# Multi-level token embedding, linear attention and a top-4 mixture of experts

A Trainium2 kernel in raw Bass, and a series of changes to it. Each change is traced through the code, then its result is given.

The kernel gathers three levels of token features, projects them into `h_all`, applies linear attention over eight batches and adds the result back. The scalar and vector engines split each normalised row into fp16 high and low parts in one of four `rowb` slots, with four ones, the gate weights and a row number, and Pool scatters the rows into `xs` grouped by chosen expert. `store_pads` places pad rows behind each expert's rows. In the expert loop the sync engine loads row tiles through transposing DMAs into `Ct` and their weights into `Gw`, the tensor engine runs the gated two-layer network, and Pool adds the weighted results into `out` and `acc_odd`. Named semaphores order the engines, and many scratch buffers share the one SBUF tensor `R`.

## The inputs

The reference program's inputs, by name, type and shape:

~~~text
x: float32 [8, 3, 64, 64]
L0_tok_W0: float32 [64, 48]
L0_tok_b0: float32 [64]
L0_tok_W1: float32 [64, 192]
L0_tok_b1: float32 [64]
L0_tok_W2: float32 [64, 768]
L0_tok_b2: float32 [64]
L0_tok_Wf: float32 [192, 192]
L0_tok_bf: float32 [192]
L0_tok_idx0: int32 [4096]
L0_tok_idx1: int32 [1024]
L0_tok_idx2: int32 [256]
L0_attn_W_qkv: float32 [192, 576]
L0_attn_W_out: float32 [192, 192]
L0_attn_b_out: float32 [192]
L0_ffn_norm_scale: float32 [192]
L0_ffn_gate_w: float32 [16, 192]
L0_ffn_gate_b: float32 [16]
L0_ffn_mlp1_w: float32 [16, 768, 192]
L0_ffn_mlp1_b: float32 [16, 768]
L0_ffn_mlp2_w: float32 [16, 192, 384]
L0_ffn_mlp2_b: float32 [16, 192]
~~~

## The kernel

This version passes the check below. Parts that the changes do not touch are left out, as marked.

~~~python
import numpy as np
import concourse.bass as bass
from concourse import mybir
from contextlib import ExitStack
F32 = mybir.dt.float32
F16 = mybir.dt.float16
I32 = mybir.dt.int32
U32 = mybir.dt.uint32
ALU = mybir.AluOpType
ACT = mybir.ActivationFunctionType
AX = mybir.AxisListType
P = 128
NB, NTOK, D = 8, 256, 192
NT = NB * NTOK // P
ROWS = NB * NTOK
D1 = D - P
EMB, GP, CH = 64, 16, 3
HD = 16
NH, NH0 = D // HD, P // HD
HW = HD + 1
ND0 = NH0 * HW
NDW = NH * HW
QW = 2 * P
NE, TOPK, HID = 16, 4, 384
QT = ROWS // P
TILES = ROWS * TOPK // P + NE - 1
STEPS = TILES
RING = 8
CRING = 4
ROWC = D1 + 5
CAP = ROWS + P
HC = HID // P
CW = 2 * P
ROWW = CW + 2 * NE
ONE = 2 * D + D1
BUFS = 4
S1 = 2.0 ** 9
S2 = 2.0 ** 9
SA = 2.0 ** 9
SQ = 2.0 ** 9
LN_EPS, RMS_EPS, ATT_EPS = 1e-5, 1e-5, 1e-6
LIMIT, ALPHA = 7.0, 1.702
SIGMAX = float(1.0 / (1.0 + np.exp(-np.float64(LIMIT * ALPHA))))
MAGIC = 1597463007.0
def build(nc, x0, x1, x2, idx, w0t, w1t, w2t, wft, bcol, wqk, wo, gw, gb, m1a, m1c, m2, sraw,
          c32, c16, p1, p2, pads, out):
    with ExitStack() as ctx:
        def sb(name, shape, dt=F32):
            return ctx.enter_context(nc.sbuf_tensor(name, shape, dt))
        def sem(name):
            return ctx.enter_context(nc.semaphore(name))
        xs = nc.dram_tensor("xs", [NE * CAP + P, ROWW], F32, kind="Internal").ap()
        acc_odd = nc.dram_tensor("acc_odd", [ROWS + P, D], F32, kind="Internal").ap()
        W1s = sb("W1s", [P, NE, 4, 2 * HID], F16)
        W2s = sb("W2s", [P, NE, 2, HC * D], F16)
        C32 = sb("C32", [P, 128 + ND0 + 16 + 2 + NE])
        C16 = sb("C16", [P, 128 * 3 + ND0 + 2 * NE + P], F16)
        srow_raw = sb("srow_raw", [P, 4])
        srow = sb("srow", [P, 3])
        ident, bmask = C32[:, 0:128], C32[:, 128:128 + ND0]
        c0 = 128 + ND0
        iota16, pcol, offcol, capb = (C32[:, c0:c0 + NE], C32[:, c0 + 16:c0 + 17], C32[:, c0 + 17:c0 + 18],
                                      C32[:, c0 + 18:c0 + 18 + NE])
        ident16, ustrict, ones16 = C16[:, 0:128], C16[:, 128:256], C16[:, 256:384]
        den16 = C16[:, 384:384 + ND0]
        base16 = C16[:, 384 + ND0:384 + ND0 + 2 * NE]
        bcol16 = C16[0:ROWC, 384 + ND0 + 2 * NE:384 + ND0 + 2 * NE + P]
        idx_sb = sb("idx_sb", [P, 42 + NT], I32)
        WF0 = sb("WF0", [P, D])
        WF1 = sb("WF1", [D1 + 1, D])
        BC = sb("BC", [P, 2])
        WA = sb("WA", [P, 2 * (QW + 2 * D) + 2 * D])
        WQK = WA[:, 0:2 * (QW + 2 * D)].rearrange("p (k n) -> p k n", k=2)
        WO = WA[:, 2 * (QW + 2 * D):2 * (QW + 2 * D) + 2 * D].rearrange("p (k n) -> p k n", k=2)
        WQK16 = sb("WQK16", [P, 4, QW + 2 * D], F16)
        GW = sb("GW", [P, 2, NE])
        GS = sb("GS", [P, 2, NE])
        GS16 = sb("GS16", [P, 4, NE], F16)
        GB = sb("GB", [P, NE])
        lz = sb("lz", [P, D])
        h_all = sb("h_all", [P, NT, D])
        RW = 11136
        R = sb("R", [P, RW])
# ... lines 84 to 100 left out
        G = 2 * HID
# ... lines 102 to 129 left out
        def raw(e):
            if e < NE - 2:
                return W1r[:, e + 2, 0:G], W1r[0:ROWC, e + 2, G:2 * G], W2r[:, e + 2, :]
            if e == NE - 2:
                a = 2 * 2 * D
                return hw[:, a + 192:a + 192 + G], hw[0:ROWC, a + 192 + G:a + 192 + 2 * G], hw[:, a + 192 + 2 * G:a + 192 + 2 * G + HC * D]
            return G1w, raw_c15, raw_d15
# ... lines 137 to 149 left out
        assert mark[0] <= RW - 2 * ROWS
        rowb = carve([BUFS, 2, ROWW])
        rows = rowb.rearrange("p s t n -> p (s t n)").bitcast(F16).rearrange("p (s t n) -> p s t n", s=BUFS, t=2)
        att, zz = carve([2, D]), carve([2, 2 * NH])
        attT = carve([2, 256])
        tp = carve([2, D])
        g_all = carve([NT, NE])
        tpT = WA[:, 0:768].bitcast(F16).rearrange("p (s c n) -> p s c n", s=2, c=3)
        oh = WA[:, 1024:1280].rearrange("p (s t k e) -> p s t k e", s=2, t=2, k=TOPK)
        mx8, ix8 = carve([2, 8]), carve([2, 8], U32)
        ixf, ew, es = carve([2, TOPK]), carve([2, 2, TOPK]), carve([2])
        ohw = carve([2, TOPK, NE])
        Mx, Mall = carve([NT, NE], F16), carve([NB, NE], F16)
        sl_i = carve([BUFS, 8], I32)
        mark[0] = tail
        cnt_i, cnt, tt_e = carve([NE], I32), carve([6, NE]), carve([6])
        mark[0] = 4 * D
        Ct = carve([CRING, 4, P], F16)
        sg, lin, uu, av = (carve([2, HID]) for _ in range(4))
        ah, al = carve([2, HID], F16), carve([2, HID], F16)
        yv = carve([4, D])
        tab = sb("tab", [1, 2, P], I32)
        prow = sb("prow", [1, NE], I32)
        Gw = carve([RING, NE + 1])
        pairs = [ctx.enter_context(nc.psum_tensor(f"pair{k}", [P, 2, 512], F32)) for k in range(4)]
        bank = [pairs[(k + 1) // 2 % 4][:, (k + 1) % 2, :] for k in range(8)]
        kvb = pairs[1]
        hntb = bank[0][:, 0:384].bitcast(F16)
        tptb = bank[7][:, 0:384].bitcast(F16)
        l1pair = [pairs[3], pairs[2]]
        l0bank = [bank[2], bank[7]]
        s_c = sem("s_consts_loaded"); s_idx = sem("s_idx_loaded"); s_lw = sem("s_level_weights_loaded")
        s_aw = sem("s_attention_weights_loaded")
        s_raw = [sem(f"s_expert_loaded{e}") for e in range(NE)]
        s_dup = sem("s_high_tails_doubled")
        s_sr = sem("s_scales_ready"); s_hi = sem("s_high_parts"); s_lo = sem("s_low_parts");
        s_g2 = sem("s_level2_gathered"); s_g1 = sem("s_level1_gathered"); s_g0 = [sem(f"s_level0_gathered{k}") for k in range(2)]
        s_by = sem("s_by_batch"); s_x = sem("s_level_matmul"); s_xe = sem("s_level_copied_by_vector"); s_xa = sem("s_level_copied_by_scalar")
        s_ms = sem("s_constants_set")
        s_h = sem("s_h_matmul"); s_he = sem("s_h_copied")
        s_dv = sem("s_vector_chain")
        s_hn = sem("s_hn"); s_hh = sem("s_hn_high"); s_hr = sem("s_hn_rows"); s_hnt = sem("s_hn_transposed"); s_hnte = sem("s_hnT_copied")
        s_kv = sem("s_kv"); s_q = sem("s_q"); s_ke = sem("s_k_parts"); s_qe = sem("s_q_parts")
        s_phk = sem("s_phi_k"); s_phq = sem("s_phi_q")
        s_stt = sem("s_state"); s_kvm = sem("s_state_masked"); s_nd = sem("s_num_den"); s_atr = sem("s_att_rows"); s_att_t = sem("s_att_transposed")
        s_att = sem("s_attT_copied"); s_o = sem("s_attention_out"); s_h2 = sem("s_h2")
        s_tp = sem("s_tp"); s_th = sem("s_high_rows"); s_tpt = sem("s_tp_transposed"); s_tpte = sem("s_tpT_copied")
        s_ga = sem("s_gate"); s_row = sem("s_rows_ready")
        s_z = sem("s_zero_rows"); s_zd = sem("s_zeros_stored")
        s_mv = sem("s_second_statistics"); s_rr = sem("s_second_roots")
        s_gs = sem("s_gate_weights_scaled"); s_gc = sem("s_gates_copied"); s_ah = sem("s_attention_weights_high"); s_al = sem("s_attention_weights_low")
        s_nx = sem("s_top_negated"); s_ex = sem("s_top_exp"); s_cb = sem("s_comb_ready")
        s_mr = sem("s_members"); s_ma = sem("s_members_summed"); s_rp = sem("s_rank"); s_ru = sem("s_rank_used"); s_sl = sem("s_slots")
        s_idr = sem("s_row_numbers"); s_sct = [sem(f"s_rows_scattered{k}") for k in range(2)]
        s_cn = sem("s_counts"); s_pr = sem("s_pad_starts"); s_pad = sem("s_pads_stored")
        s_base = sem("s_base"); s_based = sem("s_base_stored")
        s_tabt = sem("s_table_columns"); s_tabp = sem("s_table_row"); s_tab = sem("s_table_ready")
        s_gr = [sem(f"s_tile_loaded{k}") for k in range(RING)]
        s_ct = [sem(f"s_tile_transposed{k}") for k in range(CRING)]; s_l1 = sem("s_hidden"); s_sg = sem("s_sigmoid")
        s_lin = sem("s_linear_clipped"); s_u = sem("s_gated"); s_a = sem("s_a"); s_at = sem("s_a_transposed"); s_ahi = sem("s_a_high"); s_alo = sem("s_a_low")
        s_l2 = sem("s_y"); s_y = sem("s_y_weighted"); s_sc = [sem(f"s_scattered{k}") for k in range(2)]
        s_fin = sem("s_final")
        block = ctx.enter_context(nc.Block())
        def wait(eng, s, v):
            if v > 0:
                eng.wait_ge(s, v)
        NCONST = 3 * 16
        def store_pads(eng, experts):
            eng.wait_ge(s_pr, 1)
            for e in experts:
                a = eng.value_load(prow[0:1, e:e + 1], min_val=0, max_val=NE * CAP - P)
                eng.dma_start(xs[bass.ds(a, P), :], pads).then_inc(s_pad, 16)
        @block.sync
        def _(sp):
            sp.dma_start(idx_sb[:, :], idx).then_inc(s_idx, 16)
            sp.dma_start(C32[:, :], c32).then_inc(s_c, 16)
            sp.dma_start(C16[:, :], c16).then_inc(s_c, 16)
            sp.dma_start(srow_raw[:, :], sraw).then_inc(s_c, 16)
            def load_expert(e):
                a, c, d = raw(e)
                sp.dma_start(a, m1a[e, :, :]).then_inc(s_raw[e], 16)
                sp.dma_start(c[0:D1, :], m1c[e, 0:D1, :]).then_inc(s_raw[e], 16)
                sp.dma_start(c[D1:ROWC, :], m1c[e, D1:ROWC, :]).then_inc(s_raw[e], 16)
                sp.dma_start(d, m2[e, :, :]).then_inc(s_raw[e], 16)
# ... lines 234 to 250 left out
            sp.dma_start(out[ROWS:ROWS + P, :], lz[:, :]).then_inc(s_zd, 16)
            sp.dma_start(xs[NE * CAP:NE * CAP + P, :], pads).then_inc(s_pad, 16)
            ov = out[0:ROWS, :].rearrange("(t p) n -> p t n", p=P)
            for b in range(NB):
# ... lines 255 to 261 left out
            for t in range(STEPS):
                off = sp.value_load(tab[0:1, 1, t:t + 1], min_val=0, max_val=NE * CAP)
                if t >= RING:
                    sp.wait_ge(s_sc[t % 2], 16 * ((t - RING) // 2 + 1))
                sp.dma_start(Gw[:, t % RING, :], xs[bass.ds(off, P), CW:CW + NE + 1]).then_inc(s_gr[t % RING], 16)
                if t >= CRING:
                    sp.wait_ge(s_l1, t - CRING + 1)
                for c in range(4):
                    sp.dma_start(Ct[:, t % CRING, c, :], xs[bass.ds(off, P), D1 * c:D1 * (c + 1)].bitcast(F16),
                                 transpose=True).then_inc(s_ct[t % CRING], 16)
        @block.gpsimd
        def _(po):
            po.memset(lz[:, :], 0.0).then_inc(s_z, 1)
            po.wait_ge(s_z, 1)
            po.memset(CT1[D1:D1 + 1, :], 1.0).then_inc(s_ms, 1)
            po.wait_ge(s_ms, 1)
            po.wait_ge(s_idx, 16)
            def take(dst, src, col, s):
                po.indirect_dma_start(out=dst, out_offset=None, in_=src,
                                      in_offset=bass.IndirectOffsetOnAxis(ap=idx_sb[:, col:col + 1], axis=0)).then_inc(s, 16)
            for j in range(2):
                take(G2w[:, 384 * j:384 * (j + 1)], x2, 40 + j, s_g2)
            for j in range(8):
                take(G1w[:, 96 * j:96 * (j + 1)], x1, 32 + j, s_g1)
            for k in range(2):
                for j in range(16):
                    q = 16 * k + j
                    take(G0w[:, 24 * q:24 * (q + 1)], x0, q, s_g0[k])
            po.wait_ge(s_h, 1)
            po.wait_ge(s_lo, NE)
            po.memset(vx[:, :, :, :], 1.0).then_inc(s_ms, 1)
            po.wait_ge(s_ms, 2)
            po.wait_ge(s_h, NB)
            po.memset(attT[D1:D1 + 1, 1, :], 1.0).then_inc(s_ms, 1)
            po.wait_ge(s_ms, 3)
            po.memset(rows[:, :, :, ONE + 4:2 * CW], 0.0)
            po.memset(rowb[:, :, :, CW + NE + 1:ROWW], 0.0)
            po.memset(rows[:, :, :, ONE:ONE + 4], 1.0).then_inc(s_ms, 1)
            po.wait_ge(s_ms, 4)
            po.memset(Mall[:, 0, :], 0.0).then_inc(s_ma, 1)
            for b in range(NB):
                q = b % BUFS
                po.wait_ge(s_sl, b + 1)
                po.tensor_copy(rowb[:, q, :, CW + NE:CW + NE + 1].bitcast(I32),
                               idx_sb[:, 42 + 2 * b:42 + 2 * b + 2].rearrange("p (t n) -> p t n", n=1)).then_inc(s_idr, 1)
                po.wait_ge(s_idr, b + 1)
                for j in range(2):
                    for k in range(TOPK):
                        n = TOPK * j + k
                        wait(po, s_sct[n % 2], 16 * (4 * b + n // 2))
                        po.indirect_dma_start(out=xs, out_offset=bass.IndirectOffsetOnAxis(ap=sl_i[:, q, n:n + 1], axis=0),
                                              in_=rowb[:, q, j, :], in_offset=None).then_inc(s_sct[n % 2], 16)
            po.wait_ge(s_tab, 1)
            for k in range(2):
                po.wait_ge(s_sct[k], 16 * 4 * NB)
            po.wait_ge(s_zd, 16 * (NT + 2))
            po.wait_ge(s_based, 16 * NB)
            for t in range(STEPS):
                po.wait_ge(s_y, t + 1)
                po.wait_ge(s_gr[t % RING], 16 * (t // RING + 1))
                wait(po, s_sc[t % 2], 16 * (t // 2))
                li = Gw[:, t % RING, NE:NE + 1].bitcast(I32)
                po.indirect_dma_start(out=(out, acc_odd)[t % 2], out_offset=bass.IndirectOffsetOnAxis(ap=li, axis=0),
                                      in_=yv[:, t % 4, :], in_offset=None, compute_op=ALU.add).then_inc(s_sc[t % 2], 16)
            for k in range(2):
                po.wait_ge(s_sc[k], 16 * ((STEPS + 1 - k) // 2))
            po.dma_start(out[0:ROWS, :], acc_odd[0:ROWS, :], accum_op=ALU.add, max_dma_last_dim=4096).then_inc(s_fin, 16)
            po.wait_ge(s_fin, 16)
        chain = {}
        def link(eng, ins):
            chain["n"] = chain.get("n", 0) + 1
            ins.then_inc(s_dv, 1)
            eng.wait_ge(s_dv, chain["n"])
        @block.vector
        def _(ve):
            ve.wait_ge(s_c, NCONST)
            ve.tensor_scalar(srow[:, :], srow_raw[:, 0:3], S1, None, ALU.mult).then_inc(s_sr, 1)
# ... lines 339 to 348 left out
            def copy_split(dst, k, n, h):
                ve.wait_ge(s_x, n)
                ve.tensor_copy(dst[:, :, 4 * k:4 * k + 4, :],
                               bank[k][0:96, :].rearrange("p (b h g) -> p h b g", b=4, h=h)).then_inc(s_xe, 1)
            def by_batch0(k):
                ve.wait_ge(s_by, 1)
                ve.wait_ge(s_g0[k], 16 * 16)
                ve.tensor_copy(B0r[:, k].rearrange("p b (j c) -> p j b c", j=16), G0[:, k]).then_inc(s_by, 1)
            def copy_x0(k):
                ve.wait_ge(s_x, 15 + 4 * k)
                ve.tensor_copy(X0T[:, 0, :], bank[0][0:48, :]).then_inc(s_xe, 1)
            def copy_level0(k):
                ve.wait_ge(s_x, 16 + 4 * k)
                ve.tensor_scalar(CT0v[0:EMB, 0:4, k, :], l0bank[0][0:EMB, :].rearrange("p (b t) -> p b t", b=4),
                                 BC[0:EMB, 0:1], None, ALU.add).then_inc(s_xe, 1)
# ... lines 364 to 407 left out
            def rsqrt(y, v, s0):
                link(ve, ve.tensor_scalar(y.bitcast(I32), v.bitcast(I32), -0.5, MAGIC, ALU.mult, ALU.add))
                for _ in range(3):
                    link(ve, ve.scalar_tensor_tensor(out=s0, in0=y, scalar=-0.5, in1=v, op0=ALU.mult, op1=ALU.mult))
                    link(ve, ve.tensor_tensor(s0, s0, y, ALU.mult))
                    link(ve, ve.scalar_tensor_tensor(out=y, in0=s0, scalar=1.5, in1=y, op0=ALU.add, op1=ALU.mult))
            def first_statistics(b0, b1):
                t0, t1 = 2 * b0, 2 * b1
                for t in range(t0, t1):
                    ve.wait_ge(s_he, t // 2 + 1)
                    ins = ve.bn_stats(bst[:, t, :], h_all[:, t, :])
                link(ve, ins)
                for t in range(t0, t1):
                    ins = ve.bn_aggr(mv[:, t, :], bst[:, t, :])
                link(ve, ins)
                link(ve, ve.tensor_scalar(ve1[:, t0:t1], mv[:, t0:t1, 1], LN_EPS, None, ALU.add))
                rsqrt(rs1[:, t0:t1], ve1[:, t0:t1], nw[:, t0:t1])
# ... lines 425 to 432 left out
            def low_normal(b):
                p = b % 2
                ve.wait_ge(s_hh, b + 1)
                ve.tensor_tensor(hr[:, p, :, D:D + D1], hn[:, :, P:D], hr[:, p, :, P:D], ALU.subtract)
                ve.tensor_tensor(hr[:, p, :, D + D1:2 * D], hn[:, :, 0:P], hr[:, p, :, 0:P], ALU.subtract).then_inc(s_hr, 1)
            def phi_k(b):
                p = b % 2
                ve.wait_ge(s_ke, b + 1)
                wait(ve, s_stt, b - 1)
                ve.scalar_tensor_tensor(out=phk[:, p, :, :], in0=ek, scalar=1.0, in1=rk,
                                        op0=ALU.min, op1=ALU.add).then_inc(s_phk, 1)
            def phi_q(b):
                p = b % 2
                ve.wait_ge(s_qe, b + 1)
                wait(ve, s_nd, b)
                ve.scalar_tensor_tensor(out=phq.rearrange("p k n -> p (k n)"), in0=eq, scalar=1.0, in1=rq,
                                        op0=ALU.min, op1=ALU.add).then_inc(s_phq, 1)
# ... lines 450 to 456 left out
            def divide(b):
                p = b % 2
                nd = bank[5][:, 0:2 * NDW].rearrange("p (g w) -> p g w", w=HW)
                z = zz[:, p, :]
                ve.wait_ge(s_nd, b + 1)
                link(ve, ve.tensor_scalar(z, nd[:, :, HD], ATT_EPS, None, ALU.add))
                link(ve, ve.reciprocal(z, z))
                wait(ve, s_att_t, b)
                ve.tensor_tensor(att.rearrange("p t (h d) -> p (t h) d", d=HD), nd[:, :, 0:HD],
                                 z.rearrange("p (g d) -> p g d", d=1).broadcast_to([P, 2 * NH, HD]),
                                 ALU.mult).then_inc(s_atr, 1)
            def second_statistics(b):
                h2 = h_all[:, 2 * b:2 * b + 2, :]
                ve.wait_ge(s_o, b + 1)
                link(ve, ve.tensor_tensor(h2, h2, bank[6][:, 0:2 * D].rearrange("p (t n) -> p t n", t=2), ALU.add))
                for j in range(2):
                    ins = ve.bn_stats(bst[:, 2 * b + j, :], h_all[:, 2 * b + j, :])
                ins.then_inc(s_h2, 1)
                ve.wait_ge(s_h2, b + 1)
                for j in range(2):
                    ins = ve.bn_aggr(mv2[:, 2 * b + j, :], bst[:, 2 * b + j, :])
                ins.then_inc(s_mv, 1)
            def roots(b):
                p = b % 2
                var, mean = mv2[:, 2 * b:2 * b + 2, 1], mv2[:, 2 * b:2 * b + 2, 0]
                f = "p a t -> p (a t)"
                y, v = rr[:, p, :, :].rearrange(f), vv[:, p, :, :].rearrange(f)
                s0, s1, s2 = nw2[:, p, 0, :], nw2[:, p, 1, :], nw2[:, p, 2, :]
                ve.wait_ge(s_mv, b + 1)
                wait(ve, s_base, b - 1)
                link(ve, ve.tensor_scalar(vv[:, p, 0, :], var, LN_EPS, None, ALU.add))
                link(ve, ve.scalar_tensor_tensor(out=vv[:, p, 1, :], in0=vv[:, p, 0, :], scalar=RMS_EPS, in1=var,
                                                 op0=ALU.mult, op1=ALU.add))
                rsqrt(y, v, s0)
                ve.scalar_tensor_tensor(out=s1[:, 0:2], in0=mean, scalar=-1.0, in1=rr[:, p, 0, :],
                                        op0=ALU.mult, op1=ALU.mult)
                ve.tensor_scalar(s2[:, 0:2], rr[:, p, 0, :], 1.0, None, ALU.add).then_inc(s_rr, 1)
            def second_norm(b):
                p = b % 2
                ve.wait_ge(s_rr, b + 1)
                wait(ve, s_th, b)
                for j in range(2):
                    ins = ve.tensor_scalar(tp[:, j, :], h_all[:, 2 * b + j, :], mv2[:, 2 * b + j, 0:1],
                                           rr[:, p, 1, j:j + 1], ALU.subtract, ALU.mult)
                ins.then_inc(s_tp, 1)
            def low_rows(b):
                ve.wait_ge(s_th, b + 1)
                r2 = rows[:, b % BUFS, :, :]
                ve.tensor_tensor(r2[:, :, D:D + D1], tp[:, :, P:D], r2[:, :, P:D], ALU.subtract)
                ve.tensor_tensor(r2[:, :, D + D1:2 * D], tp[:, :, 0:P], r2[:, :, 0:P], ALU.subtract).then_inc(s_row, 1)
            def gates(b):
                ve.wait_ge(s_ga, b + 1)
                ve.scalar_tensor_tensor(out=g_all[:, 2 * b:2 * b + 2, :],
                                        in0=bank[7][:, 384:416].rearrange("p (t e) -> p t e", t=2), scalar=1.0 / SQ,
                                        in1=GB[:, :].rearrange("p (t e) -> p t e", t=1).broadcast_to([P, 2, NE]),
                                        op0=ALU.mult, op1=ALU.add).then_inc(s_gc, 1)
            full = [P, 2, TOPK, NE]
            def choose(b):
                p = b % 2
                ve.wait_ge(s_gc, b + 1)
                for j in range(2):
                    ins = ve.max(mx8[:, j, :], g_all[:, 2 * b + j, :])
                link(ve, ins)
                for j in range(2):
                    ins = ve.max_index(ix8[:, j, :], mx8[:, j, :], g_all[:, 2 * b + j, :])
                ve.tensor_tensor(ew[:, p, :, :], mx8[:, :, 0:TOPK], mx8[:, :, 0:1].broadcast_to([P, 2, TOPK]),
                                 ALU.subtract).then_inc(s_nx, 1)
                link(ve, ins)
                link(ve, ve.tensor_copy(ixf[:, :, :], ix8[:, :, 0:TOPK]))
                link(ve, ve.tensor_tensor(oh[:, p], iota16.rearrange("p (a k e) -> p a k e", a=1, k=1).broadcast_to(full),
                                          ixf[:, :, :].rearrange("p t (k e) -> p t k e", e=1).broadcast_to(full), ALU.is_equal))
                with nc.allow_low_precision(reason="sums of zeros and one one are exact"):
                    ve.tensor_reduce(Mx[:, 2 * b:2 * b + 2, :], oh[:, p].rearrange("p t k e -> p t e k"), AX.X,
                                     ALU.add).then_inc(s_mr, 1)
                if b < NB - 1:
                    ve.wait_ge(s_mr, b + 1)
                    ve.wait_ge(s_ma, 2 * b + 1)
                    ve.tensor_tensor(Mall[:, b + 1, :], Mall[:, b, :], Mx[:, 2 * b, :], ALU.add).then_inc(s_ma, 1)
                    ve.wait_ge(s_ma, 2 * b + 2)
                    ve.tensor_tensor(Mall[:, b + 1, :], Mall[:, b + 1, :], Mx[:, 2 * b + 1, :], ALU.add).then_inc(s_ma, 1)
            def weights(b):
                p = b % 2
                ve.wait_ge(s_ex, b + 1)
                link(ve, ve.tensor_reduce(es[:, :], ew[:, p, :, :], AX.X, ALU.add))
                link(ve, ve.reciprocal(es[:, :], es[:, :]))
                link(ve, ve.scalar_tensor_tensor(out=ew[:, p, :, :], in0=ew[:, p, :, :], scalar=1.0 / (SA * S2),
                                                 in1=es[:, :].rearrange("p (t k) -> p t k", k=1).broadcast_to([P, 2, TOPK]),
                                                 op0=ALU.mult, op1=ALU.mult))
                link(ve, ve.tensor_tensor(ohw[:, :, :, :], oh[:, p],
                                          ew[:, p, :, :].rearrange("p t (k e) -> p t k e", e=1).broadcast_to(full), ALU.mult))
                ve.tensor_reduce(rowb[:, b % BUFS, :, CW:CW + NE], ohw[:, :, :, :].rearrange("p t k e -> p t e k"), AX.X,
                                 ALU.add).then_inc(s_cb, 1)
                ve.wait_ge(s_cb, b + 1)
            def slots(b):
                p = b % 2
                ve.wait_ge(s_rp, b + 1)
                ranks = bank[5][:, 416:416 + 2 * NE].rearrange("p (t k e) -> p t k e", t=2, k=1).broadcast_to(full)
                ve.tensor_tensor(ohw[:, :, :, :], oh[:, p], ranks, ALU.mult).then_inc(s_ru, 1)
                ve.wait_ge(s_ru, b + 1)
                with nc.allow_low_precision(reason="whole numbers below 65536"):
                    ve.tensor_reduce(sl_i[:, b % BUFS, :].rearrange("p (t k) -> p t k", t=2), ohw[:, :, :, :], AX.X,
                                     ALU.add).then_inc(s_sl, 1)
                ve.wait_ge(s_sl, b + 1)
            first_statistics(0, 2)
            normalise(0)
            low_normal(0)
            normalise(1)
            low_normal(1)
            first_statistics(2, 4)
            phi_k(0)
            phi_q(0)
            for s in range(NB):
                if s + 2 < NB:
                    normalise(s + 2)
                mask_state(s)
                if s + 2 < NB:
                    low_normal(s + 2)
                if s >= 1:
                    second_statistics(s - 1)
                divide(s)
                if s >= 3:
                    weights(s - 3)
                    slots(s - 3)
                if s >= 1:
                    roots(s - 1)
                if s == 0:
                    first_statistics(4, NB)
                if s + 1 < NB:
                    phi_k(s + 1)
                    phi_q(s + 1)
                if s >= 2:
                    gates(s - 2)
                if s >= 1:
                    second_norm(s - 1)
                if 2 <= s < NB - 1:
                    choose(s - 2)
                if s >= 1:
                    low_rows(s - 1)
            second_statistics(NB - 1)
            roots(NB - 1)
            choose(NB - 3)
            second_norm(NB - 1)
            weights(NB - 3)
            slots(NB - 3)
            low_rows(NB - 1)
            gates(NB - 2)
            choose(NB - 2)
            weights(NB - 2)
            slots(NB - 2)
            gates(NB - 1)
            choose(NB - 1)
            ve.wait_ge(s_cn, 1)
            ve.tensor_tensor(prow[:, :], bank[3][0:1, 0:NE], capb[0:1, :], ALU.add).then_inc(s_pr, 1)
            weights(NB - 1)
            slots(NB - 1)
            link(ve, ve.tensor_scalar(cnt[:, 0, :], bank[3][:, 0:NE], 127.0, None, ALU.add))
            link(ve, ve.tensor_copy(cnt_i, cnt[:, 0, :]))
            link(ve, ve.tensor_single_scalar(cnt_i, cnt_i, 7, ALU.logical_shift_right))
# ... lines 615 to 617 left out
            link(ve, ve.tensor_tensor(cnt[:, 3, :], cnt[:, 2, :], cnt[:, 1, :], ALU.subtract))
            ve.tensor_reduce(tt_e[:, 0:1], cnt[:, 4, :], AX.X, ALU.add)
            link(ve, ve.scalar_tensor_tensor(out=cnt[:, 5, :], in0=cnt[:, 3, :], scalar=float(-P), in1=capb,
                                             op0=ALU.mult, op1=ALU.add))
# ... lines 622 to 624 left out
            link(ve, ve.tensor_tensor(cnt[:, 0, :], cnt[:, 0, :], cnt[:, 5, :], ALU.mult))
            link(ve, ve.tensor_reduce(tt_e[:, 3:4], cnt[:, 0, :], AX.X, ALU.add))
            link(ve, ve.tensor_scalar(tt_e[:, 3:4], tt_e[:, 3:4], offcol, None, ALU.add))
            ve.tensor_scalar(tt_e[:, 2:3], tt_e[:, 3:4], tt_e[:, 4:5], float(NE * CAP), ALU.mult, ALU.add).then_inc(s_tabt, 1)
# ... lines 629 to 639 left out
            def times_sigmoid(t):
                p = t % 2
                ve.wait_ge(s_u, t + 1)
                ve.scalar_tensor_tensor(out=av[:, p, :], in0=sg[:, p, :], scalar=SIGMAX, in1=uu[:, p, :],
                                        op0=ALU.min, op1=ALU.mult).then_inc(s_a, 1)
            def low_half(t):
                p = t % 2
                ve.wait_ge(s_ahi, t + 1)
                ve.scalar_tensor_tensor(out=al[:, p, :], in0=bank[6][:, 0:HID], scalar=SA / (S1 * S1),
                                        in1=ah[:, p, :], op0=ALU.mult, op1=ALU.subtract).then_inc(s_alo, 1)
# ... lines 650 to 657 left out
        def _(ac):
# ... lines 659 to 663 left out
            def high(e):
                a, c, d = raw(e)
                ac.wait_ge(s_raw[e], 64)
                wait(ac, s_lo, e - 1)
                ac.activation(W1s[:, e, 0, :], a, ACT.Copy, scale=srow[:, 0:1])
                ac.activation(W1s[0:ROWC, e, 2, :], c, ACT.Copy, scale=srow[0:ROWC, 2:3])
                ac.activation(W2s[:, e, 0, :], d, ACT.Copy, scale=S2).then_inc(s_hi, 1)
            def copy_level2(k):
                ac.wait_ge(s_x, 7 + k)
                ac.activation(CT1[0:EMB, 512 * k:512 * k + 512], bank[3 + k % 2][0:EMB, :], ACT.Identity,
                              bias=BC[0:EMB, 1:2]).then_inc(s_xa, 1)
            def copy_level1(k):
                ac.wait_ge(s_x, 11 + k)
                ac.activation(CT0[EMB:P, 512 * k:512 * k + 512].rearrange("p (j n) -> p j n", j=2),
                              l1pair[k % 2][EMB:P, :, 0:256], ACT.Identity, bias=BC[EMB:P, 0:1]).then_inc(s_xa, 1)
            def copy_x0(k):
                ac.wait_ge(s_x, 17 + 4 * k)
                ac.activation(X0T[:, 1, :], bank[1][0:48, :], ACT.Copy).then_inc(s_xa, 1)
            def copy_level0(k):
                ac.wait_ge(s_x, 18 + 4 * k)
                ac.activation(CT0v[0:EMB, 4:8, k, :], l0bank[1][0:EMB, :].rearrange("p (b t) -> p b t", b=4),
                              ACT.Identity, bias=BC[0:EMB, 0:1]).then_inc(s_xa, 1)
# ... lines 686 to 701 left out
            ac.wait_ge(s_aw, 16 * 5)
            ac.activation(WQK16[:, 0, :], WQK[:, 0, :], ACT.Copy, scale=SQ)
            ac.activation(WQK16[:, 2, :], WQK[:, 1, :], ACT.Copy, scale=SQ)
            ac.wait_ge(s_gs, 1)
            ac.activation(GS16[:, 0, :], GS[:, 0, :], ACT.Copy, scale=SQ)
            ac.activation(GS16[:, 2, :], GS[:, 1, :], ACT.Copy, scale=SQ).then_inc(s_ah, 1)
            high(13)
            high(14)
# ... lines 710 to 712 left out
            def copy_h(b):
                ac.wait_ge(s_h, b + 1)
                if b == 2:
                    ac.wait_ge(s_lo, NE - 1)
                ac.activation(h_all[:, 2 * b:2 * b + 2, :], bank[4 + b % 4][:, 0:2 * D].rearrange("p (t n) -> p t n", t=2),
                              ACT.Copy).then_inc(s_he, 1)
            def high_normal(b):
                p = b % 2
                ac.wait_ge(s_hn, b + 1)
                wait(ac, s_hnt, b - 1)
                ac.activation(hr[:, p, :, 0:D], hn, ACT.Copy).then_inc(s_hh, 1)
            def copy_hnT(b):
                p = b % 2
                ac.wait_ge(s_hnt, b + 1)
                wait(ac, s_q, b - 1)
                ac.activation(hnT[:, p, :, :].rearrange("p c n -> p (c n)"), hntb, ACT.Copy).then_inc(s_hnte, 1)
            def kv_parts(b):
                p = b % 2
                ac.wait_ge(s_kv, b + 1)
                wait(ac, s_phk, b)
                wait(ac, s_stt, b - 1)
                ac.activation(ek, kvb[:, :, 0:D], ACT.Exp, scale=1.0 / SQ)
                ac.activation(rk, kvb[:, :, 0:D], ACT.Relu, scale=1.0 / SQ)
                for j in range(2):
                    ins = ac.activation(vx[:, p, j, :].rearrange("p (h w) -> p h w", w=HW)[:, :, 0:HD],
                                        kvb[:, j, D:2 * D].rearrange("p (h d) -> p h d", d=HD), ACT.Copy, scale=1.0 / SQ)
                ins.then_inc(s_ke, 1)
            def q_parts(b):
                ac.wait_ge(s_q, b + 1)
                wait(ac, s_phq, b)
                ac.activation(eq, bank[3], ACT.Exp, scale=1.0 / SQ)
                ac.activation(rq, bank[3], ACT.Relu, scale=1.0 / SQ).then_inc(s_qe, 1)
            def copy_attT(b):
                ac.wait_ge(s_att_t, b + 1)
                wait(ac, s_o, b)
                ac.activation(attT[:, 0, :], bank[6][:, 0:256], ACT.Copy)
                ac.activation(attT[0:D1, 1, :], bank[6][0:D1, 256:512], ACT.Copy).then_inc(s_att, 1)
            def high_rows(b):
                p = b % 2
                ac.wait_ge(s_tp, b + 1)
                for k in range(2):
                    wait(ac, s_sct[k], 16 * 4 * (b - BUFS + 1))
                ac.activation(rows[:, b % BUFS, :, 2 * D:2 * D + D1], tp[:, :, P:D], ACT.Copy)
                ac.activation(rows[:, b % BUFS, :, 0:D], tp, ACT.Copy).then_inc(s_th, 1)
            def copy_tpT(b):
                p = b % 2
                ac.wait_ge(s_tpt, b + 1)
                wait(ac, s_ga, b - 1)
                ac.activation(tpT[:, p, :, :].rearrange("p c n -> p (c n)"), tptb, ACT.Copy).then_inc(s_tpte, 1)
            def base(b):
                p = b % 2
                for j in range(2):
                    h = h_all[:, 2 * b + j, :]
                    ins = ac.activation(h, h, ACT.Identity, scale=nw2[:, p, 2, j:j + 1], bias=nw2[:, p, 1, j:j + 1])
                ins.then_inc(s_base, 1)
            def exp_top(b):
                ac.wait_ge(s_nx, b + 1)
                ac.activation(ew[:, b % 2, :, :], ew[:, b % 2, :, :], ACT.Exp).then_inc(s_ex, 1)
            for b in range(6):
                copy_h(b)
            high_normal(0)
            copy_h(6)
            high_normal(1)
            copy_h(7)
            copy_hnT(0)
            ac.wait_ge(s_ms, 2)
            kv_parts(0)
            q_parts(0)
            ac.wait_ge(s_ms, 3)
            for s in range(NB):
                if s + 2 < NB:
                    high_normal(s + 2)
                if s + 1 < NB:
                    copy_hnT(s + 1)
                if s >= 2:
                    copy_tpT(s - 2)
                if s >= 3:
                    exp_top(s - 3)
# ... lines 791 to 805 left out
            def sigmoid(t):
                p = t % 2
                ac.wait_ge(s_l1, t + 1)
                ac.activation(sg[:, p, :], bank[1 + 2 * p][:, 0:HID], ACT.Sigmoid, scale=ALPHA / S1).then_inc(s_sg, 1)
            def high_half(t):
                p = t % 2
                ac.wait_ge(s_at, t + 1)
                ac.activation(ah[:, p, :], bank[6][:, 0:HID], ACT.Copy, scale=SA / (S1 * S1)).then_inc(s_ahi, 1)
            def weighted(t):
                e = ac.value_load(tab[0:1, 0, t:t + 1], min_val=0, max_val=NE - 1)
                ac.wait_ge(s_l2, t + 1)
                ac.wait_ge(s_gr[t % RING], 16 * (t // RING + 1))
                if t >= 4:
                    ac.wait_ge(s_sc[t % 2], 16 * ((t - 4) // 2 + 1))
                ac.activation(yv[:, t % 4, :], bank[5][:, 0:D], ACT.Copy,
                              scale=Gw[:, t % RING, bass.ds(e, 1)]).then_inc(s_y, 1)
            for t in range(-3, STEPS):
# ... lines 823 to 829 left out
        def _(pe):
# ... lines 831 to 896 left out
            def tp_transposes(b):
# ... lines 898 to 900 left out
                for j in range(2):
                    for c in range(3):
                        ins = pe.transpose(tptb[:, 256 * c + P * j:256 * c + P * (j + 1)],
                                           rows[:, b % BUFS, j, P * c:P * (c + 1)], ident16)
                ins.then_inc(s_tpt, 1)
            def kv(b):
                p = b % 2
# ... lines 908 to 971 left out
            def gate(b):
                p = b % 2
                pe.wait_ge(s_tpte, b + 1)
                for j in range(2):
                    t = slice(P * j, P * (j + 1))
# ... lines 977 to 983 left out
            def keep_busy(n):
                for _ in range(n):
                    mm(bank[1], ident16, W2s[:, 0, 0, 0:512], start=True, stop=True)
# ... lines 987 to 1053 left out
            def expert(t):
                return bass.ds(pe.value_load(tab[0:1, 0, t:t + 1], min_val=0, max_val=NE - 1), 1)
# ... lines 1056 to 1070 left out
            def hidden_transposes(t):
                pe.wait_ge(s_a, t + 1)
                wait(pe, s_alo, t)
                for m in range(HC):
                    ins = pe.transpose(bank[6][:, P * m:P * (m + 1)], av[:, t % 2, P * m:P * (m + 1)], ident)
                ins.then_inc(s_at, 1)
# ... lines 1077 to 1098 left out
def kernel(x, L0_tok_W0, L0_tok_b0, L0_tok_W1, L0_tok_b1, L0_tok_W2, L0_tok_b2, L0_tok_Wf, L0_tok_bf,
# ... lines 1100 to 1106 left out
    A = _np.asarray
# ... lines 1108 to 1139 left out
    c32 = _np.zeros((P, c0 + 18 + NE), f32)
    c32[:, 0:128] = _np.eye(P)
    c32[:, 128:c0] = (r[:, None] // HD) == (_np.arange(ND0)[None, :] // HW)
    c32[:, c0:c0 + NE] = _np.arange(NE)
    c32[:, c0 + 16] = r
    c32[:, c0 + 17] = P * r - NE * CAP
    c32[:, c0 + 18:c0 + 18 + NE] = CAP * _np.arange(NE)
    c16 = _np.zeros((P, 384 + ND0 + 2 * NE + P), _np.float16)
    c16[:, 0:128] = _np.eye(P)
    c16[:, 128:256] = r[:, None] < r[None, :]
    c16[:, 256:384] = 1
    c16[:, 384:384 + ND0] = _np.arange(ND0) % HW == HD
    c16[:, 384 + ND0:384 + ND0 + 2 * NE] = CAP * (_np.arange(2 * NE) % NE)
    c16[D1 + 3:ROWC, 384 + ND0 + 2 * NE:] = SA
    pat = _np.zeros((NE, 1, 2 * HID), f32)
    pat[:, 0, HID:] = 1
    b2r = _np.concatenate([A(L0_ffn_mlp2_b), _np.zeros((NE, 2 * HID - D), f32)], axis=1)[:, None]
    m1c = _np.concatenate([m1[:, P:D], b1[:, None], b1[:, None], pat, b2r, b2r], axis=1)
    def interpolation(n):
        pos = _np.clip((_np.arange(NTOK, dtype=f32) + f32(0.5)) * f32(n / NTOK) - f32(0.5), 0, n - 1)
        lo = _np.floor(pos).astype(_np.int32)
        hi = _np.minimum(lo + 1, n - 1)
        w = (pos - lo).astype(f32)
        m = _np.zeros((n, NTOK), f32)
        _np.add.at(m, (lo, _np.arange(NTOK)), 1 - w)
        _np.add.at(m, (hi, _np.arange(NTOK)), w)
        return m
    p1 = _np.tile(interpolation(64), (2, 1))
    m16 = interpolation(16)
    p2 = _np.zeros((P, 512), f32)
    for q in range(8):
        p2[16 * q:16 * q + 16, 256 * (q % 2):256 * (q % 2) + 256] = m16
    pads = _np.zeros((P, ROWW), f32)
    pads.view(_np.float16)[:, ONE:ONE + 4] = 1
    pads[:, CW + NE] = (ROWS + r).astype(_np.int32).view(f32)
    arrays = {"x0": x0, "x1": x1, "x2": x2, "idx": idx, "w0t": A(L0_tok_W0).T, "w1t": A(L0_tok_W1).T,
              "w2t": A(L0_tok_W2).T, "wft": wft, "bcol": bcol, "wqk": wqk, "wo": wo,
              "gw": gw, "gb": gb, "m1a": m1[:, 0:P], "m1c": m1c, "m2": m2,
              "sraw": sraw, "c32": c32, "c16": c16, "p1": p1, "p2": p2, "pads": pads}
    arrays = {k: _np.ascontiguousarray(v) for k, v in arrays.items()}
    nc = _bacc.Bacc("TRN2", target_bir_lowering=False, num_devices=1)
    aps = {k: nc.dram_tensor(f"in_{k}", v.shape, _mybir.dt.from_np(v.dtype), kind="ExternalInput").ap()
           for k, v in arrays.items()}
    out = nc.dram_tensor("out", (ROWS + P, D), F32, kind="ExternalOutput").ap()
    build(nc, out=out, **aps)
    got = _run(nc, [{f"in_{k}": v for k, v in arrays.items()}], core_ids=[0])
    return got.results[0]["out"][0:ROWS].reshape(NB, NTOK, D)
~~~

## The check

Each version is built for the chip and then run in the instruction-level simulator with its race detector on. The run must end, and the outputs must be finite and agree with the reference within bounds. A version can fail by a data race (a PSUM bank conflict among them), a semaphore race, a deadlock, NaN or inf, wrong values, a read of memory that it has not written, or a refusal by the build. The simulator fills memory that was never written with NaN and refuses most reads of bytes that still belong to an earlier tile.

## Change 1, to the kernel above

~~~diff
--- before.py
+++ after.py
@@ -31,7 +31,7 @@
 CAP = ROWS + P
 HC = HID // P
 CW = 2 * P
-ROWW = CW + 2 * NE
+ROWW = CW + NE + 1
 ONE = 2 * D + D1
 BUFS = 4
 S1 = 2.0 ** 9
@@ -295,7 +295,6 @@
             po.memset(attT[D1:D1 + 1, 1, :], 1.0).then_inc(s_ms, 1)
             po.wait_ge(s_ms, 3)
             po.memset(rows[:, :, :, ONE + 4:2 * CW], 0.0)
-            po.memset(rowb[:, :, :, CW + NE + 1:ROWW], 0.0)
             po.memset(rows[:, :, :, ONE:ONE + 4], 1.0).then_inc(s_ms, 1)
             po.wait_ge(s_ms, 4)
             po.memset(Mall[:, 0, :], 0.0).then_inc(s_ma, 1)
~~~

The change sets `ROWW` to `CW + NE + 1`, so that rows in `rowb`, `xs` and `pads` end at the row-number word, and removes the memset of the words after it. Two things are to be checked: whether the transposing loads into `Ct` read the right bytes at the new row pitch of `xs`, and whether the buffers carved after `rowb` overlap no live data at their shifted places in `R`.

`xs`, `pads` and `rowb` all take `ROWW`, now 273 words, so the scatter and `bass.ds(off, P)` step rows by one pitch. Columns stay: load `c` takes words 64c to 64c + 63, so `c = 3` ends at word 255, and `Gw` takes words 256 to 272, the row's last. The 32-byte alignment that the Trainium skill's DMA page sets for a transpose concerns SBUF, where each `Ct` piece is 256 bytes. The deleted memset would be empty and carried no `s_ms` increment. The loads read the intended bytes.

`rowb` falls from 2304 to 2184 words, so the buffers carved from `att` to `sl_i` slide down 120 words together and stay disjoint. Pool writes `attT` and `Mall` after waits for `s_lo` at 16 and `s_h` at 8. Vector writes to the others follow `phi_q(0)`, which waits for `s_qe`; `q_parts(0)` raises it after `copy_h(7)` waited for `s_h` at 8 and after `ac.wait_ge(s_ms, 2)`, which follows `s_lo` at 16. Raw weights and level inputs are spent by then.

Verdict: it passes the check.

Result: the version passed the check.

## Change 2, to the kernel above

~~~diff
--- before.py
+++ after.py
@@ -30,9 +30,8 @@
 ROWC = D1 + 5
 CAP = ROWS + P
 HC = HID // P
-CW = 2 * P
-ROWW = CW + 2 * NE
-ONE = 2 * D + D1
+ROWW = 2 * P
+CW = D + D1 // 2 + 2
 BUFS = 4
 S1 = 2.0 ** 9
 S2 = 2.0 ** 9
@@ -193,7 +192,7 @@
         s_phk = sem("s_phi_k"); s_phq = sem("s_phi_q")
         s_stt = sem("s_state"); s_kvm = sem("s_state_masked"); s_nd = sem("s_num_den"); s_atr = sem("s_att_rows"); s_att_t = sem("s_att_transposed")
         s_att = sem("s_attT_copied"); s_o = sem("s_attention_out"); s_h2 = sem("s_h2")
-        s_tp = sem("s_tp"); s_th = sem("s_high_rows"); s_tpt = sem("s_tp_transposed"); s_tpte = sem("s_tpT_copied")
+        s_tp = sem("s_tp"); s_th = sem("s_high_rows"); s_tail = sem("s_high_tails"); s_tpt = sem("s_tp_transposed"); s_tpte = sem("s_tpT_copied")
         s_ga = sem("s_gate"); s_row = sem("s_rows_ready")
         s_z = sem("s_zero_rows"); s_zd = sem("s_zeros_stored")
         s_mv = sem("s_second_statistics"); s_rr = sem("s_second_roots")
@@ -294,14 +293,14 @@
             po.wait_ge(s_h, NB)
             po.memset(attT[D1:D1 + 1, 1, :], 1.0).then_inc(s_ms, 1)
             po.wait_ge(s_ms, 3)
-            po.memset(rows[:, :, :, ONE + 4:2 * CW], 0.0)
             po.memset(rowb[:, :, :, CW + NE + 1:ROWW], 0.0)
-            po.memset(rows[:, :, :, ONE:ONE + 4], 1.0).then_inc(s_ms, 1)
+            po.memset(rows[:, :, :, 2 * CW - 4:2 * CW], 1.0).then_inc(s_ms, 1)
             po.wait_ge(s_ms, 4)
             po.memset(Mall[:, 0, :], 0.0).then_inc(s_ma, 1)
             for b in range(NB):
                 q = b % BUFS
                 po.wait_ge(s_sl, b + 1)
+                po.wait_ge(s_tail, b + 1)
                 po.tensor_copy(rowb[:, q, :, CW + NE:CW + NE + 1].bitcast(I32),
                                idx_sb[:, 42 + 2 * b:42 + 2 * b + 2].rearrange("p (t n) -> p t n", n=1)).then_inc(s_idr, 1)
                 po.wait_ge(s_idr, b + 1)
@@ -752,8 +751,8 @@
                 ac.wait_ge(s_tp, b + 1)
                 for k in range(2):
                     wait(ac, s_sct[k], 16 * 4 * (b - BUFS + 1))
-                ac.activation(rows[:, b % BUFS, :, 2 * D:2 * D + D1], tp[:, :, P:D], ACT.Copy)
                 ac.activation(rows[:, b % BUFS, :, 0:D], tp, ACT.Copy).then_inc(s_th, 1)
+                ac.activation(rows[:, b % BUFS, :, 2 * D:2 * D + D1], tp[:, :, P:D], ACT.Copy).then_inc(s_tail, 1)
             def copy_tpT(b):
                 p = b % 2
                 ac.wait_ge(s_tpt, b + 1)
@@ -1170,7 +1169,7 @@
     for q in range(8):
         p2[16 * q:16 * q + 16, 256 * (q % 2):256 * (q % 2) + 256] = m16
     pads = _np.zeros((P, ROWW), f32)
-    pads.view(_np.float16)[:, ONE:ONE + 4] = 1
+    pads.view(_np.float16)[:, 2 * CW - 4:2 * CW] = 1
     pads[:, CW + NE] = (ROWS + r).astype(_np.int32).view(f32)
     arrays = {"x0": x0, "x1": x1, "x2": x2, "idx": idx, "w0t": A(L0_tok_W0).T, "w1t": A(L0_tok_W1).T,
               "w2t": A(L0_tok_W2).T, "wft": wft, "bcol": bcol, "wqk": wqk, "wo": wo,
~~~

The change packs rows into 256 words, with weights directly after the four ones, and splits `high_rows` so that `s_th` precedes the tail copy, which signals new `s_tail`. Two things are to be checked: whether `tp` stays unchanged until the tail copy has read it, and whether the partitions of `Ct` that the expert matmuls contract hold only row values and constants meant for them.

`second_norm(b)` writes all 192 columns of `tp[:, j, :]` for both `j`. Its guard on readers of the previous `tp` is `wait(ve, s_th, b)`. In `high_rows` the copy into `rows[:, b % BUFS, :, 0:D]` now raises `s_th`, and the copy from `tp[:, :, P:D]` stands after it and raises `s_tail`, for which Pool waits before the scatter.

After the loop come `second_statistics(NB - 1)`, `roots(NB - 1)` and `choose(NB - 3)`. Their waits on the tensor and scalar engines are `s_o` at `NB`, which rests on `copy_attT(NB - 1)`, and `s_base` at `NB - 2`, raised by `base(NB - 3)`; on the scalar engine both stand ahead of the tail copy of `high_rows(NB - 2)`. `second_norm(NB - 1)` then needs only `s_rr` at `NB` and `s_th` at `NB - 1`, so it may overwrite columns 128 to 191 while the scalar engine still reads them. That is a race on `tp`.

For `Ct`, the `c = 3` load takes words 192 to 255. `CW` is 226, so gate weights enter as fp16 halves, some of them NaN patterns: a second fault. Those loads need `tab`, whose columns raise `s_tabt` after `slots(NB - 1)`, later than `second_norm(NB - 1)`, so the race comes first.

Verdict: it fails with a data race.

Result: the version failed with a data race.

~~~text
RaceCondition: Single-core race (core 0)
WRITE(R) without proper synchronization with prior op READ(R) which is Activation instruction #197, but this WRITE is only synchronized with Activation instructions through #196.
Prior Instruction I-6790 : ACT Activation out=[dt.float16@R_set+14952:[[22272, 128], [512, 2], [1, 64]]] in=[dt.float32@R_set+9380:[[11136, 128], [192, 2], [1, 64]], 0, 1, 0] func=ActivationFunctionType.Copy  update:S[s_high_tails]++1
[cut]
~~~

## Change 3, to the kernel above

~~~diff
--- before.py
+++ after.py
@@ -30,9 +30,8 @@
 ROWC = D1 + 5
 CAP = ROWS + P
 HC = HID // P
-CW = 2 * P
-ROWW = CW + 2 * NE
-ONE = 2 * D + D1
+ROWW = 2 * P
+CW = D + D1 // 2 + 2
 BUFS = 4
 S1 = 2.0 ** 9
 S2 = 2.0 ** 9
@@ -294,9 +293,8 @@
             po.wait_ge(s_h, NB)
             po.memset(attT[D1:D1 + 1, 1, :], 1.0).then_inc(s_ms, 1)
             po.wait_ge(s_ms, 3)
-            po.memset(rows[:, :, :, ONE + 4:2 * CW], 0.0)
             po.memset(rowb[:, :, :, CW + NE + 1:ROWW], 0.0)
-            po.memset(rows[:, :, :, ONE:ONE + 4], 1.0).then_inc(s_ms, 1)
+            po.memset(rows[:, :, :, 2 * CW - 4:2 * CW], 1.0).then_inc(s_ms, 1)
             po.wait_ge(s_ms, 4)
             po.memset(Mall[:, 0, :], 0.0).then_inc(s_ma, 1)
             for b in range(NB):
@@ -1170,7 +1168,7 @@
     for q in range(8):
         p2[16 * q:16 * q + 16, 256 * (q % 2):256 * (q % 2) + 256] = m16
     pads = _np.zeros((P, ROWW), f32)
-    pads.view(_np.float16)[:, ONE:ONE + 4] = 1
+    pads.view(_np.float16)[:, 2 * CW - 4:2 * CW] = 1
     pads[:, CW + NE] = (ROWS + r).astype(_np.int32).view(f32)
     arrays = {"x0": x0, "x1": x1, "x2": x2, "idx": idx, "w0t": A(L0_tok_W0).T, "w1t": A(L0_tok_W1).T,
               "w2t": A(L0_tok_W2).T, "wft": wft, "bcol": bcol, "wqk": wqk, "wo": wo,
~~~

The change shortens each row to 256 words by placing the gate weights and row number directly after the four ones, and drops the zero fill between. Two things are to be checked: whether the `Ct` partitions read by the expert matmuls hold only intended values, and whether `s_th`, `s_row` and `s_cb` still order every write of a `rowb` row before its readers.

`CW` becomes 192 + 32 + 2 = 226, so gate weights occupy words 226 to 241 and the row number word 242. The transposing load with `c = 3` still reads words 192 to 255 of `xs` as 128 fp16 values. Columns 384 to 447 are the high tail and 448 to 451 the ones; columns 452 to 483 are now halves of fp32 weights. Partition 68 of `Ct`, the last of `ROWC`, gets such a half.

The low half of an fp32 weight is sixteen mantissa bits. Read as fp16, five of them are the exponent, and all five are set in about one word of 32. A full tile has 128 rows with four nonzero weights each, 512 low halves, so about sixteen of them read as NaN.

`low_rows` waits for `s_th`, `weights` waits for its own `s_cb` before `slots`, and Pool waits for `s_sl` before it scatters. No wait moved, and the words written are disjoint. The order holds, so the weight bits reach `xs` intact and the load reads NaN from it.

Verdict: it produces NaN or inf.

Result: the version produced NaN or inf.

~~~text
NonfiniteError: xs has 14 nan elements, 0.08544921875%
~~~

## Change 4, to the kernel above

~~~diff
--- before.py
+++ after.py
@@ -1170,7 +1170,7 @@
     for q in range(8):
         p2[16 * q:16 * q + 16, 256 * (q % 2):256 * (q % 2) + 256] = m16
     pads = _np.zeros((P, ROWW), f32)
-    pads.view(_np.float16)[:, ONE:ONE + 4] = 1
+    pads.view(_np.float16)[:, 2 * CW - 4:2 * CW] = 1
     pads[:, CW + NE] = (ROWS + r).astype(_np.int32).view(f32)
     arrays = {"x0": x0, "x1": x1, "x2": x2, "idx": idx, "w0t": A(L0_tok_W0).T, "w1t": A(L0_tok_W1).T,
               "w2t": A(L0_tok_W2).T, "wft": wft, "bcol": bcol, "wqk": wqk, "wo": wo,
~~~

The change moves the four fp16 ones in the host array `pads` from columns starting at `ONE` to the last four columns before the gate weights. Two things are to be checked: whether pad rows in a tile yield finite values that add nothing to the first `ROWS` rows of `out`, and whether every routed row in `xs` keeps its own ones, untouched by `store_pads`.

Host `pads` is zero except for the row number `ROWS + r` and four ones, now at fp16 columns 508 to 511. In `Ct` they land on partitions 124 to 127 of piece 3. A pad row thus brings finite values, with zeros for its features and at columns 448 to 451. Its weights, words 256 to 271, are zero, so `weighted` scales its result by zero. Its index sends the add to rows 2048 to 2175, while the final add reads `acc_odd[0:ROWS, :]` and the host returns `[0:ROWS]`. The first 2048 rows gain nothing from pads.

Routed rows take their ones from `po.memset(rows[:, :, :, ONE:ONE + 4], 1.0)`, which stands, and each scatter copies a whole 288-word row. `prow` is an expert's count plus `CAP * e`, so `store_pads` starts one row past its routed rows. A count is at most 2048, and 2048 + 128 = 2176 = `CAP`, so pads end inside that expert's region. No routed row is touched.

Verdict: it passes the check.

Result: the version passed the check.
